# A change to a kernel

A Trainium2 kernel in Tile for eight cores. Each change is traced through the code before it is run; then its result is given, and at the end why.

## The inputs

From the reference program:

~~~python
kernel_name = 'mk_prb_d1_jaxref_r8_a4b6ab'
~~~

The reference program's inputs, by name, type and shape, before any split over the cores:

~~~text
L0_attn_hidden_states: bfloat16 [4, 256, 256]
L0_attn_w_qkv: bfloat16 [256, 8192]
L0_attn_w_z: bfloat16 [256, 4096]
L0_attn_w_b: bfloat16 [256, 32]
L0_attn_w_a: bfloat16 [256, 32]
L0_attn_w_out: bfloat16 [4096, 256]
L0_attn_conv_w: bfloat16 [8192, 4]
L0_attn_dt_bias: bfloat16 [32]
L0_attn_A_log: bfloat16 [32]
L0_attn_norm_weight: bfloat16 [128]
L0_ffn_router_w: bfloat16 [256, 8]
L0_ffn_w1: bfloat16 [8, 256, 1024]
L0_ffn_w2: bfloat16 [8, 512, 256]
L0_ffn_w_gate: bfloat16 [256, 1024]
L0_ffn_w_up: bfloat16 [256, 1024]
L0_ffn_w_down: bfloat16 [1024, 256]
~~~

## The kernel

This version passes the check below.

~~~python
import numpy as np
import ml_dtypes
import concourse.bass as bass
import concourse.tile as tile
from concourse import mybir
from concourse.kernels.custom_comms import mesh
A = mybir.AluOpType
AF = mybir.ActivationFunctionType
BF = mybir.dt.bfloat16
F32 = mybir.dt.float32
CORES = ("core_a", "core_b", "hbm")
def input_shard_spec():
    return {
        "L0_attn_w_z": (None, CORES),
        "L0_attn_w_b": (None, CORES),
        "L0_attn_w_a": (None, CORES),
        "L0_attn_w_out": (CORES, None),
        "L0_attn_dt_bias": (CORES,),
        "L0_attn_A_log": (CORES,),
        "L0_ffn_w1": (CORES, None, None),
        "L0_ffn_w2": (CORES, None, None),
        "L0_ffn_w_gate": (None, CORES),
        "L0_ffn_w_up": (None, CORES),
        "L0_ffn_w_down": (CORES, None),
    }
def bc(ap, axis, n):
    shape = list(ap.shape)
    shape[axis] = n
    return ap.broadcast_to(shape)
def _consts():
    p = np.arange(128)[:, None]
    f = np.arange(128)[None, :]
    ident = (p == f).astype(np.float32)
    sl = (p > f).astype(np.float32)
    u = (p <= f).astype(np.float32)
    c = np.arange(64)[None, :]
    q = p % 64
    ic = (q == c).astype(np.float32)
    bdn = np.where((c > q) & (c // 32 == q // 32), -1.0, 0.0)
    return np.concatenate([ident, sl, u, ic, bdn], axis=1).astype(ml_dtypes.bfloat16)
def kernel(tc: tile.TileContext, ins: dict, outs: list) -> None:
    nc = tc.nc
    V, S, P, T = nc.vector, nc.scalar, nc.gpsimd, nc.tensor
    out = outs[0]
    g = lambda n: ins["L0_" + n]
    x_in = g("attn_hidden_states")
    groups = [list(range(8))]
    cdram = nc.inline_tensor(_consts(), name="cmasks")
    low_np = (np.arange(8)[None, :] < np.arange(8)[:, None]).astype(ml_dtypes.bfloat16)
    lowdram = nc.inline_tensor(np.ascontiguousarray(low_np), name="lowmask")
    with tc.sbuf_pool(name="sb", bufs=1) as sb, tc.sbuf_pool(name="wk", bufs=2) as wk, \
            tc.psum_pool(name="pa", bufs=2) as pap, tc.psum_pool(name="pg", bufs=4) as pgp, \
            tc.psum_pool(name="pf", bufs=2) as pfp:
        def pa(dtype=F32):
            return pap.tile([128, 512 if dtype == F32 else 1024], dtype, name="pa", tag="pa")
        def pg(dtype=F32):
            return pgp.tile([128, 512 if dtype == F32 else 1024], dtype, name="pg", tag="pg")
        def pf(dtype=F32):
            return pfp.tile([128, 512 if dtype == F32 else 1024], dtype, name="pf", tag="pf")
        turn = [0]
        def evx():
            turn[0] += 1
            return "AADAD"[turn[0] % 5] == "A"
        def evac(e, out, in_):
            (S.copy if e else V.tensor_copy)(out=out, in_=in_)
        act_groups = [[]]
        def grouped(**kw):
            ins_ = S.activation(**kw).ins
            if len(act_groups) > 1:
                for e in act_groups[-2]:
                    tc.add_manual_dep(ins_, e.name, mybir.DependencyInfo(mybir.DependencyClass.NoSync, mybir.DependencyReason.DATA), reason="table order")
            act_groups[-1].append(ins_)
        def expln(**kw):
            grouped(**kw)
        def silu(out, in_):
            grouped(out=out, in_=in_, func=AF.Silu)
        last_wave = [None]
        bank = [0]
        def pw6():
            bank[0] += 1
            return (pa if bank[0] % 3 == 0 else pg)()
        def mmw(*a, **kw):
            last_wave[0] = T.matmul(*a, **kw).ins
        def evacn(e, out, in_):
            if e:
                S.activation(out=out, in_=in_, func=AF.Copy, scale=-1.0)
            else:
                V.tensor_scalar(out=out, in0=in_, scalar1=-1.0, scalar2=None, op0=A.mult)
        kt = lambda ap: ap.rearrange("(k p) c -> p k c", p=128)
        xs = sb.tile([128, 8, 256], BF, name="xs", tag="xs")
        xv = x_in[:, :, :].rearrange("b (h p) d -> p (b h) d", p=128)
        nc.sync.dma_start(out=xs[:, 0:4, :], in_=xv[:, 0:4, :])
        nc.scalar.dma_start(out=xs[:, 4:8, :], in_=xv[:, 4:8, :])
        cm = sb.tile([128, 512], BF, name="cm")
        nc.scalar.dma_start(out=cm[:], in_=cdram[:, :])
        ident, SL, U = cm[:, 0:128], cm[:, 128:256], cm[:, 256:384]
        IC, BDN = cm[:, 384:448], cm[:, 448:512]
        wsm = sb.tile([128, 2, 17], BF, name="wsm")
        dtA = sb.tile([128, 2, 4], BF, name="dtA")
        P.dma_start(out=dtA[:, 0, :], in_=bc(g("attn_dt_bias")[:].rearrange("(o c) -> o c", o=1), 0, 128))
        P.dma_start(out=dtA[:, 1, :], in_=bc(g("attn_A_log")[:].rearrange("(o c) -> o c", o=1), 0, 128))
        nc.sync.dma_start(out=wsm[:, :, 9:13], in_=kt(g("attn_w_a")[:, :]))
        nc.sync.dma_start(out=wsm[:, :, 13:17], in_=kt(g("attn_w_b")[:, :]))
        pid = nc.sync.partition_id()
        wqkv, cwd = g("attn_w_qkv"), g("attn_conv_w")
        wqk = sb.tile([128, 2, 2, 256], BF, name="wqk")
        wv_ = sb.tile([128, 2, 512], BF, name="wv_")
        cw = sb.tile([128, 8, 4], BF, name="cw")
        for q in range(2):
            nc.sync.dma_start(out=wqk[:, :, q, :], in_=kt(wqkv[:, bass.ds(pid * 256 + 2048 * q, 256)]))
        for q in range(2):
            nc.sync.dma_start(out=cw[:, 2 * q:2 * q + 2, :], in_=cwd[bass.ds(pid * 256 + 2048 * q, 256), :].rearrange("(t p) j -> p t j", p=128))
        nc.sync.dma_start(out=wsm[:, :, 0:8], in_=kt(g("ffn_router_w")[:, :]))
        nc.sync.dma_start(out=wsm[:, :, 8:9], in_=kt(g("ffn_router_w")[:, bass.ds(pid, 1)]))
        lowm = sb.tile([128, 8], BF, name="lowm")
        nc.sync.dma_start(out=lowm[:], in_=bc(lowdram[bass.ds(pid, 1), :], 0, 128))
        nc.sync.dma_start(out=wv_[:], in_=kt(wqkv[:, bass.ds(pid * 512 + 4096, 512)]))
        nc.sync.dma_start(out=cw[:, 4:8, :], in_=cwd[bass.ds(pid * 512 + 4096, 512), :].rearrange("(t p) j -> p t j", p=128))
        wz = sb.tile([128, 2, 512], BF, name="wz")
        nc.sync.dma_start(out=wz[:], in_=kt(g("attn_w_z")[:, :]))
        w1 = sb.tile([128, 2, 1024], BF, name="w1")
        nc.sync.dma_start(out=w1[:], in_=g("ffn_w1")[0, :, :].rearrange("(k p) c -> p k c", p=128))
        wga, wup = sb.tile([128, 2, 128], BF, name="wga"), sb.tile([128, 2, 128], BF, name="wup")
        nc.sync.dma_start(out=wga[:], in_=kt(g("ffn_w_gate")[:, :]))
        nc.sync.dma_start(out=wup[:], in_=kt(g("ffn_w_up")[:, :]))
        w2 = sb.tile([128, 4, 256], BF, name="w2")
        nc.sync.dma_start(out=w2[:], in_=g("ffn_w2")[0, :, :].rearrange("(k p) c -> p k c", p=128))
        wdn = sb.tile([128, 256], BF, name="wdn")
        nc.sync.dma_start(out=wdn[:], in_=g("ffn_w_down")[:, :])
        wo = sb.tile([128, 4, 256], BF, name="wo")
        nc.sync.dma_start(out=wo[:], in_=kt(g("attn_w_out")[:, :]))
        nw = sb.tile([128, 1], BF, name="nw")
        nc.sync.dma_start(out=nw[:], in_=g("attn_norm_weight")[:].rearrange("(p o) -> p o", o=1))
        xo = sb.tile([128, 2, 128], BF, name="xo")
        nc.sync.dma_start(out=xo[:], in_=x_in[:, :, :].rearrange("(b e) s d -> b s e d", e=2)[bass.ds(pid // 4, 1), bass.ds(((pid // 2) % 2) * 128, 128), :, bass.ds((pid % 2) * 128, 128)].rearrange("b p e d -> (b p) e d"))
        S.preload_act_table_set("natural_log_exp_and_others")
        ones = sb.tile([128, 128], BF, name="ones")
        V.memset(ones[:], 1.0)
        mhalf = sb.tile([128, 16], F32, name="mhalf")
        V.memset(mhalf[:], -0.5)
        phalf = sb.tile([128, 16], F32, name="phalf")
        V.memset(phalf[:], 0.5)
        mx = sb.tile([128, 8, 4, 260], BF, name="mx")
        V.memset(mx[:, :, :, 0:4], 0.0)
        TTF = [sb.tile([128, 4, 4, 128], BF, name=f"TTF{c}") for c in range(2)]
        warm = pa()
        for _ in range(12):
            T.matmul(warm[:].rearrange("p (h i) -> p h i", h=4), lhsT=ones[:], rhs=bc(ones[:].unsqueeze(1), 1, 4), start=True, stop=True)
        st = sb.tile([128, 8, 6], F32, name="st")
        mv = sb.tile([128, 8, 2], F32, name="mv")
        rstd = sb.tile([128, 8], F32, name="rstd")
        nmr = sb.tile([128, 8], F32, name="nmr")
        epsc = sb.tile([128, 1], F32, name="epsc")
        V.memset(epsc[:], 1e-5)
        xn = sb.tile([128, 8, 256], BF, name="xn", tag="xn")
        xrT = sb.tile([128, 2, 1024], BF, name="xrT", tag="xrT")
        xnT = sb.tile([128, 2, 1024], BF, name="xnT")
        for hf in range(2):
            for k in range(2):
                pt = pg(BF)
                for t in range(4):
                    T.transpose(pt[:, t * 128:(t + 1) * 128], xs[:, hf * 4 + t, k * 128:(k + 1) * 128], ident)
                S.copy(out=xrT[:, k, hf * 512:(hf + 1) * 512], in_=pt[:, 0:512])
        for hf in range(2):
            hs = slice(4 * hf, 4 * hf + 4)
            for t in range(4 * hf, 4 * hf + 4):
                V.bn_stats(out=st[:, t, :], in_=xs[:, t, :])
                V.bn_aggr(out=mv[:, t, :], in_=st[:, t, :])
            expln(out=rstd[:, hs], in_=mv[:, hs, 1], func=AF.Ln, bias=epsc[:])
            expln(out=rstd[:, hs], in_=rstd[:, hs], func=AF.Exp, scale=-0.5)
            V.scalar_tensor_tensor(out=nmr[:, hs], in0=mv[:, hs, 0], scalar=-1.0, in1=rstd[:, hs], op0=A.mult, op1=A.mult)
            for t in range(4 * hf, 4 * hf + 4):
                V.tensor_scalar(out=xn[:, t, :], in0=xs[:, t, :], scalar1=rstd[:, t:t + 1], scalar2=nmr[:, t:t + 1], op0=A.mult, op1=A.add)
            for k in range(2):
                pt = pg(BF)
                for t in range(4):
                    T.transpose(pt[:, t * 128:(t + 1) * 128], xn[:, hf * 4 + t, k * 128:(k + 1) * 128], ident)
                evac(k, xnT[:, k, hf * 512:(hf + 1) * 512], pt[:, 0:512])
        ps = pa()
        for t in range(8):
            for k in range(2):
                T.matmul(ps[:, t * 17:(t + 1) * 17], lhsT=xrT[:, k, t * 128:(t + 1) * 128], rhs=wsm[:, k, :], start=(k == 0), stop=(k == 1))
        cs_ps = pa()
        for k in range(2):
            T.matmul(cs_ps[:, 0:17], lhsT=ones[:], rhs=wsm[:, k, :], start=(k == 0), stop=(k == 1))
        cs = sb.tile([128, 17], F32, name="cs")
        V.tensor_copy(out=cs[:], in_=cs_ps[:, 0:17])
        pj = sb.tile([128, 8, 17], F32, name="pj")
        pj2 = sb.tile([128, 8, 17], F32, name="pj2")
        b8 = lambda ap, n: bc(ap.unsqueeze(2), 2, n)
        V.tensor_tensor(out=pj[:], in0=ps[:, 0:136].rearrange("p (t c) -> p t c", c=17), in1=b8(rstd[:], 17), op=A.mult)
        V.tensor_tensor(out=pj2[:], in0=b8(nmr[:], 17), in1=bc(cs[:].unsqueeze(1), 1, 8), op=A.mult)
        V.tensor_tensor(out=pj[:], in0=pj[:], in1=pj2[:], op=A.add)
        def proj(ct, mk=pf, flip=0):
            w = lambda k: wqk[:, k, ct // 2, (ct % 2) * 128:(ct % 2) * 128 + 128] if ct < 4 else wv_[:, k, (ct - 4) * 128:(ct - 3) * 128]
            for hf in range(2):
                pp = mk()
                for k in range(2):
                    T.matmul(pp[:], lhsT=w(k), rhs=xnT[:, k, hf * 512:(hf + 1) * 512], start=(k == 0), stop=(k == 1))
                evac((hf + flip) % 2, mx[:, ct, 2 * hf:2 * hf + 2, 4:260], pp[:].rearrange("p (b t) -> p b t", b=2))
        for c in range(2):
            P.memset(TTF[c][64:128, :, :, 0:64], 0.0)
        dg = sb.tile([128, 8, 4, 64], BF, name="dg", tag="dg")
        for c in range(8):
            P.tensor_tensor(out=dg[:, c, :, :], in0=bc(IC.unsqueeze(1), 1, 4), in1=bc(cw[:, c, :].unsqueeze(2), 2, 64), op=A.mult)
        for ct in (0, 2, 1, 3):
            proj(ct)
        ab = sb.tile([128, 2, 8, 4], F32, name="ab")
        aa = sb.tile([128, 8, 4], F32, name="aa")
        gg = sb.tile([128, 8, 4], F32, name="gg")
        g16 = sb.tile([128, 8, 4], BF, name="g16")
        lnb = sb.tile([128, 8, 4], BF, name="lnb")
        eA = sb.tile([128, 4], F32, name="eA")
        h8 = lambda ap: bc(ap.unsqueeze(1), 1, 8)
        expln(out=eA[:], in_=dtA[:, 1, :], func=AF.Exp)
        V.tensor_tensor(out=aa[:], in0=pj[:, :, 9:13], in1=h8(dtA[:, 0, :]), op=A.add)
        V.scalar_tensor_tensor(out=ab[:, 0], in0=aa[:], scalar=-1.0, in1=aa[:], op0=A.mult, op1=A.max)
        V.tensor_scalar(out=ab[:, 1], in0=pj[:, :, 13:17], scalar1=-80.0, scalar2=None, op0=A.max)
        expln(out=ab[:], in_=ab[:], func=AF.Exp, scale=-1.0)
        expln(out=ab[:], in_=ab[:], func=AF.Ln, bias=1.0)
        V.scalar_tensor_tensor(out=gg[:], in0=aa[:], scalar=0.0, in1=ab[:, 0], op0=A.max, op1=A.add)
        V.scalar_tensor_tensor(out=gg[:], in0=gg[:], scalar=-1.0, in1=h8(eA[:]), op0=A.mult, op1=A.mult)
        V.tensor_scalar(out=lnb[:], in0=ab[:, 1], scalar1=-1.0, scalar2=None, op0=A.mult)
        V.tensor_copy(out=g16[:], in_=gg[:])
        E = sb.tile([128, 8, 4, 128], BF, name="E")
        NA = sb.tile([128, 8, 4, 128], BF, name="NA")
        E21 = sb.tile([128, 4, 2, 4, 128], BF, name="E21")
        LO, HI = slice(0, 64), slice(64, 128)
        hv2 = (LO, HI)
        GB = sb.tile([128, 2, 4, 2, 64], BF, name="GB")
        gUc = [sb.tile([128, 4, 4, 128], BF, name="gU0", tag="xs"), sb.tile([128, 4, 4, 128], BF, name="gU1", tag="xn")]
        gU = lambda t: gUc[t % 2][:, t // 2]
        def decay(t):
            sg = pa()
            T.matmul(sg[:].rearrange("p (h i) -> p h i", h=4), lhsT=ident, rhs=bc(lnb[:, t, :].unsqueeze(2), 2, 128), start=True, stop=False)
            T.matmul(sg[:], lhsT=SL, rhs=gU(t).rearrange("p h i -> p (h i)"), start=False, stop=True)
            expln(out=E[:, t], in_=sg[:].rearrange("p (h i) -> p h i", h=4), func=AF.Exp)
        def decay21(b):
            sg = pa()
            T.matmul(sg[:].rearrange("p (h i) -> p h i", h=4), lhsT=SL, rhs=bc(g16[:, 2 * b, :].unsqueeze(2), 2, 128), start=True, stop=False)
            T.matmul(sg[:].rearrange("p (h i) -> p h i", h=4), lhsT=ident, rhs=bc(lnb[:, 2 * b, :].unsqueeze(2), 2, 128), start=False, stop=False)
            T.matmul(sg[:], lhsT=ones[:], rhs=gU(2 * b + 1).rearrange("p h i -> p (h i)"), start=False, stop=True)
            expln(out=E21[:, b, 0], in_=sg[:].rearrange("p (h i) -> p h i", h=4), func=AF.Exp)
        xnR = sb.tile([128, 2, 1024], BF, name="xnR")
        def route():
            rt1 = sb.tile([128, 8, 8], F32, name="rt1")
            rt2 = sb.tile([128, 8, 8], F32, name="rt2")
            own = bc(pj[:, :, 8:9], 2, 8)
            V.tensor_tensor(out=rt1[:], in0=pj[:, :, 0:8], in1=own, op=A.is_equal)
            V.tensor_tensor(out=rt1[:], in0=rt1[:], in1=h8(lowm[:]), op=A.mult)
            V.tensor_tensor(out=rt2[:], in0=pj[:, :, 0:8], in1=own, op=A.is_gt)
            V.tensor_tensor(out=rt1[:], in0=rt1[:], in1=rt2[:], op=A.add)
            rank = sb.tile([128, 8], F32, name="rank")
            V.tensor_reduce(out=rank[:], in_=rt1[:], axis=mybir.AxisListType.X, op=A.add)
            den = sb.tile([128, 8], F32, name="den")
            V.tensor_scalar(out=den[:], in0=d2[:, :, 0], scalar1=1.0, scalar2=None, op0=A.add)
            V.reciprocal(out=den[:], in_=den[:])
            V.scalar_tensor_tensor(out=rank[:], in0=rank[:], scalar=1.5, in1=d2[:, :, 1], op0=A.is_lt, op1=A.mult)
            V.tensor_tensor(out=rw[:], in0=rank[:], in1=den[:], op=A.mult)
            rwb = sb.tile([128, 1024], BF, name="rwb")
            for hf in range(2):
                pw = pf()
                for t in range(4):
                    T.matmul(pw[:, t * 128:(t + 1) * 128], lhsT=bc(rw[:, 4 * hf + t:4 * hf + t + 1], 1, 128), rhs=ident, start=True, stop=True)
                S.copy(out=rwb[:, hf * 512:(hf + 1) * 512], in_=pw[:])
                for k in range(2):
                    P.tensor_tensor(out=xnR[:, k, hf * 512:(hf + 1) * 512], in0=xnT[:, k, hf * 512:(hf + 1) * 512], in1=rwb[:, hf * 512:(hf + 1) * 512], op=A.mult)
        rw = sb.tile([128, 8], BF, name="rw")
        m8 = sb.tile([128, 8, 8], F32, name="m8")
        for t in range(8):
            V.max(out=m8[:, t, :], in_=pj[:, t, 0:8])
        d2 = sb.tile([128, 8, 2], F32, name="d2")
        V.tensor_tensor(out=d2[:, :, 0], in0=m8[:, :, 1], in1=m8[:, :, 0], op=A.subtract)
        V.tensor_tensor(out=d2[:, :, 1], in0=pj[:, :, 8], in1=m8[:, :, 0], op=A.subtract)
        expln(out=d2[:], in_=d2[:], func=AF.Exp)
        route()
        act_groups.append([])
        KQ = sb.tile([128, 2, 2, 2, 512], BF, name="KQ", tag="KQ")
        sq = sb.tile([128, 2, 2, 2, 512], BF, name="sq", tag="sq")
        def conv_kq(kh, kq):
                ct = (1 - kq) * 2 + kh
                pc = [pg(), pg()]
                for j in range(4):
                    for a in range(2):
                        for th in range(2):
                            T.matmul(pc[a][hv2[th], :].rearrange("p (b t) -> p b t", b=2), lhsT=dg[hv2[a], ct, j, :], rhs=mx[hv2[a], ct, 2 * th:2 * th + 2, 1 + j:257 + j], start=(j == 0), stop=(j == 3), tile_position=(64 * a, 64 * th))
                for a in range(2):
                    silu(out=KQ[:, kh, kq, a, :], in_=pc[a][:])
                V.tensor_tensor(out=sq[:, kh, kq], in0=KQ[:, kh, kq], in1=KQ[:, kh, kq], op=A.mult)
        with tc.high_priority(offset=120):
            for kh in range(2):
                for kq in range(2):
                    conv_kq(kh, kq)
        pss = [pg(), pg()]
        for kh in range(2):
            for kq in range(2):
                for bl in range(2):
                    for c in range(2):
                        col = ((bl * 2 + c) * 2 + kh) * 2 + kq
                        o = bl * 256 + c * 128
                        for a in range(2):
                            for th in range(2):
                                T.matmul(pss[th][:, col:col + 1], lhsT=sq[hv2[th], kh, kq, a, o:o + 128], rhs=ones[hv2[th], 0:1], start=(a == 0), stop=(a == 1), tile_position=(64 * th, 0))
        ssq = sb.tile([128, 4, 2, 2, 2], F32, name="ssq")
        for th in range(2):
            V.tensor_scalar(out=ssq[:, 2 * th:2 * th + 2].rearrange("p b c k q -> p (b c k q)"), in0=pss[th][:, 0:16], scalar1=1e-6, scalar2=None, op0=A.add)
        rk2 = sb.tile([128, 4, 2, 2], F32, name="rk2")
        V.reciprocal(out=rk2[:], in_=ssq[:, :, :, :, 0])
        rki = sb.tile([128, 4, 2, 2], F32, name="rki")
        rqc = sb.tile([128, 4, 2, 2], F32, name="rqc")
        for t in (1, 5, 3, 7):
            P.tensor_tensor(out=gU(t), in0=bc(U.unsqueeze(1), 1, 4), in1=bc(g16[:, t, :].unsqueeze(2), 2, 128), op=A.mult)
        act_groups.append([])
        G1 = sb.tile([128, 4, 2, 2, 256], BF, name="G1")
        G2 = sb.tile([128, 4, 2, 2, 128], BF, name="G2")
        XTA = [sb.tile([128, 4, 2, 2, 64], BF, name=f"XTA{c}") for c in range(2)]
        def gscale(e, out, in_, sc):
            if e:
                S.activation(out=out, in_=in_, func=AF.Copy, scale=sc)
            else:
                V.tensor_scalar(out=out, in0=in_, scalar1=sc, scalar2=None, op0=A.mult)
        def gram(bl, c):
            n = 256 if c == 0 else 128
            G = G1 if c == 0 else G2
            o = bl * 256 + c * 128
            for kh in range(2):
                pp = [pg(), pg()]
                pv = [p_[:, 0:2 * n].rearrange("p (q t) -> p q t", q=2) for p_ in pp]
                for a in range(2):
                    for th in range(2):
                        T.matmul(pv[th], lhsT=KQ[hv2[th], kh, 0, a, o:o + 128], rhs=KQ[hv2[th], kh, :, a, o:o + n], start=(a == 0), stop=(a == 1), tile_position=(64 * th, 0))
                for th in range(2):
                    b = 2 * th + bl
                    gscale((kh + th) % 2, G[:, b, kh], pv[th], rk2[:, b, c, kh:kh + 1])
            for hv in hv2:
                for b in (bl, bl + 2):
                    V.tensor_tensor(out=GB[hv, c, b], in0=G[hv, b, :, 0, hv], in1=bc(BDN[hv, :].unsqueeze(1), 1, 2), op=A.mult)
        def xta(bl, c):
            for b in (bl, bl + 2):
                for hv in hv2:
                    V.tensor_tensor(out=XTA[c][hv, b], in0=bc(GB[hv, c, b].unsqueeze(2), 2, 2), in1=E[hv, 2 * b + c, :, hv].rearrange("p (s m) j -> p s m j", s=2), op=A.mult)
        km = lambda ap: ap.rearrange("p (k m) i -> p k m i", k=2)
        def np_(t, q, e):
            b, c = t // 2, t % 2
            src = G1[:, b, :, q, 0:128] if c == 0 else G2[:, b, :, q, :]
            if q:
                e.tensor_tensor(out=src, in0=src, in1=bc(U.unsqueeze(1), 1, 2), op=A.mult)
            e.tensor_tensor(out=km((E if q else NA)[:, t]), in0=bc(src.unsqueeze(2), 2, 2), in1=km(E[:, t]), op=A.mult)
        def np21(b):
            for q in (1, 0):
                P.tensor_tensor(out=km(E21[:, b, q]), in0=bc(G1[:, b, :, q:q + 1, 128:256], 2, 2), in1=km(E21[:, b, 0]), op=A.mult)
        vv = sb.tile([128, 8, 4, 128], BF, name="vv")
        vs = vv
        zs = sb.tile([128, 8, 512], BF, name="zs")
        act = sb.tile([128, 5, 1024], BF, name="act")
        def vconv(b):
            pc = [pf(), pf()]
            for c in range(2):
                for h in range(4):
                    o = (c * 4 + h) * 64
                    for j in range(4):
                        for a in range(2):
                            T.matmul(pc[a][:, o:o + 64], lhsT=mx[hv2[a], 4 + h, b, c * 128 + 1 + j:c * 128 + 129 + j], rhs=dg[hv2[a], 4 + h, j, :], start=(j == 0), stop=(j == 3), tile_position=(64 * a, 0))
            for a in range(2):
                silu(out=vv[:, 2 * b:2 * b + 2, :, 64 * a:64 * a + 64], in_=pc[a][:].rearrange("p (c h x) -> p c h x", c=2, h=4))
            for t in (2 * b, 2 * b + 1):
                for kh in range(2):
                    V.tensor_scalar(out=vs[:, t, 2 * kh:2 * kh + 2, :], in0=vv[:, t, 2 * kh:2 * kh + 2, :], scalar1=rki[:, t // 2, t % 2, kh:kh + 1], scalar2=None, op0=A.mult)
        def zproj(t):
            pz = pf()
            for k in range(2):
                T.matmul(pz[:], lhsT=xnT[:, k, t * 128:(t + 1) * 128], rhs=wz[:, k, :], start=(k == 0), stop=(k == 1))
            silu(out=zs[:, t, :], in_=pz[:])
        def glu(i, hf, mk, mk2):
            tk = slice(hf * 512, hf * 512 + 512)
            pgt = mk()
            for k in range(2):
                lw = w1[:, k, i * 128:(i + 1) * 128] if i < 4 else wga[:, k, :]
                m_ = T.matmul(pgt[:], lhsT=lw, rhs=xnT[:, k, tk], start=(k == 0), stop=(k == 1)).ins
                if k == 0 and last_wave[0] is not None:
                    tc.add_manual_dep(m_, last_wave[0].name, mybir.DependencyInfo(mybir.DependencyClass.NoSync, mybir.DependencyReason.DATA), reason="fill behind a wave stage")
            sgl = wk.tile([128, 512], BF, name="sgl", tag="sgl")
            silu(out=sgl[:], in_=pgt[:])
            pu = mk2()
            for k in range(2):
                lw = w1[:, k, 512 + i * 128:512 + (i + 1) * 128] if i < 4 else wup[:, k, :]
                T.matmul(pu[:], lhsT=lw, rhs=(xnR if i < 4 else xnT)[:, k, tk], start=(k == 0), stop=(k == 1))
            V.tensor_tensor(out=act[:, i, tk], in0=pu[:], in1=sgl[:], op=A.mult)
        wos = sb.tile([128, 4, 256], BF, name="wos")
        nwf = sb.tile([128, 1], F32, name="nwf")
        def prep():
            V.tensor_scalar(out=rqc[:], in0=ssq[:, :, :, :, 1], scalar1=1.28e-4, scalar2=None, op0=A.mult)
            V.tensor_copy(out=nwf[:], in_=nw[:])
            V.tensor_scalar(out=wos[:], in0=wo[:], scalar1=nwf[:, 0:1], scalar2=None, op0=A.mult)
        def lv0(c, p, st_):
            B0 = st_["B0"]
            ps_ = [pw6(), pw6()]
            pv = [x[:].rearrange("p (b m x) -> p b m x", b=2, m=2) for x in ps_]
            for bi in range(2):
                b = p + 2 * bi
                for i in range(2):
                    for r in range(2):
                        mmw(pv[r][hv2[i], bi, :, 0:64], lhsT=IC[hv2[r], :], rhs=XTA[c][hv2[r], b, i, :, :], start=True, stop=True, tile_position=(64 * r, 64 * i))
                for m in range(2):
                    for i in range(2):
                        for r in range(2):
                            mmw(pv[r][hv2[i], bi, m, 64:128], lhsT=XTA[c][hv2[r], b, i, m, :], rhs=IC[hv2[r], :], start=True, stop=True, tile_position=(64 * r, 64 * i))
            for r in range(2):
                evac(evx(), B0[:, p::2, r], pv[r])
        def lv1(c, b, st_):
            B0, A1 = st_["B0"], st_["A1"]
            ps_ = [pw6(), pw6()]
            pv = [x[:, 0:384].rearrange("p (m x) -> p m x", m=2) for x in ps_]
            tiles = [(i, r) for i in range(2) for r in range(2)]
            go = lambda i, r, o, **kw: mmw(o, start=kw.pop("start", True), stop=True, tile_position=(64 * r, 64 * i), skip_group_check=True, **kw)
            for i, r in tiles:
                go(i, r, pv[r][hv2[i], :, 64:128], lhsT=IC[hv2[r], :], rhs=B0[hv2[r], b, i, :, 0:64])
            for i, r in tiles:
                go(i, r, pv[r][hv2[i], :, 64:128], lhsT=IC[hv2[r], :], rhs=bc(IC[hv2[r], :].unsqueeze(1), 1, 2), start=False)
            for m in range(2):
                for i, r in tiles:
                    go(i, r, pv[r][hv2[i], m, 0:64], lhsT=B0[hv2[r], b, i, m, 64:128], rhs=B0[hv2[r], b, i, m, 0:64])
                for i, r in tiles:
                    go(i, r, pv[r][hv2[i], m, 128:192], lhsT=B0[hv2[r], b, i, m, 0:64], rhs=B0[hv2[r], b, i, m, 64:128])
            for r in range(2):
                evac(evx(), A1[:, b, r], pv[r])
        def lvg(c, b, src, dst):
            ps_ = [pw6(), pw6()]
            pv = [x[:, 0:384].rearrange("p (m x) -> p m x", m=2) for x in ps_]
            tiles = [(i, r) for i in range(2) for r in range(2)]
            go = lambda i, r, o, **kw: mmw(o, start=kw.pop("start", True), stop=True, tile_position=(64 * r, 64 * i), skip_group_check=True, **kw)
            for m in range(2):
                for i, r in tiles:
                    s_ = src[hv2[r], b, i, m, :]
                    go(i, r, pv[r][hv2[i], m, 0:128], lhsT=s_[:, 128:192], rhs=s_[:, 0:128])
                for i, r in tiles:
                    s_ = src[hv2[r], b, i, m, :]
                    go(i, r, pv[r][hv2[i], m, 128:192], lhsT=s_[:, 0:64], rhs=s_[:, 128:192])
            for i, r in tiles:
                go(i, r, pv[r][hv2[i], :, 64:128], lhsT=IC[hv2[r], :], rhs=src[hv2[r], b, i, :, 64:128], start=False)
            for r in range(2):
                evac(evx(), dst[:, b, r], pv[r])
        def lv4(c, p, st_):
            A3, B4 = st_["A3"], st_["B4"]
            ps_ = [pw6(), pw6()]
            pv = [x[:].rearrange("p (b m x) -> p b m x", b=2, m=2) for x in ps_]
            tiles = [(i, r) for i in range(2) for r in range(2)]
            go = lambda i, r, o, **kw: mmw(o, start=kw.pop("start", True), stop=True, tile_position=(64 * r, 64 * i), skip_group_check=True, **kw)
            for bi in range(2):
                b = p + 2 * bi
                for m in range(2):
                    for i, r in tiles:
                        s_ = A3[hv2[r], b, i, m, :]
                        go(i, r, pv[r][hv2[i], bi, m, 0:64], lhsT=s_[:, 128:192], rhs=s_[:, 64:128])
                    for i, r in tiles:
                        s_ = A3[hv2[r], b, i, m, :]
                        go(i, r, pv[r][hv2[i], bi, m, 64:128], lhsT=s_[:, 0:64], rhs=s_[:, 128:192])
                for i, r in tiles:
                    go(i, r, pv[r][hv2[i], bi, :, 0:64], lhsT=IC[hv2[r], :], rhs=A3[hv2[r], b, i, :, 64:128], start=False)
                for i, r in tiles:
                    go(i, r, pv[r][hv2[i], bi, :, 64:128], lhsT=IC[hv2[r], :], rhs=bc(IC[hv2[r], :].unsqueeze(1), 1, 2), start=False)
            for r in range(2):
                evac(evx(), B4[:, p::2, r], pv[r])
        def lv5(c, p, st_):
            B4, TS = st_["B4"], st_["TS"]
            ps_ = [pw6(), pw6()]
            pv = [x[:].rearrange("p (b m x) -> p b m x", b=2, m=2) for x in ps_]
            for bi in range(2):
                b = p + 2 * bi
                for m in range(2):
                    for z in range(2):
                        for i in range(2):
                            for r in range(2):
                                tt, xi = B4[hv2[r], b, i, m, 0:64], B4[hv2[r], b, i, m, 64:128]
                                mmw(pv[r][hv2[i], bi, m, 64 * z:64 * z + 64], lhsT=tt if z else xi, rhs=xi if z else tt, start=True, stop=True, tile_position=(64 * r, 64 * i))
            for r in range(2):
                bs, hs = slice(p, 4, 2), slice(2 * r, 2 * r + 2)
                e_ = evx()
                evac(e_, TS[:, bs, hs, :], pv[r][:, :, :, 64:128])
                evac(e_, TTF[c][LO, bs, hs, 0:64], pv[r][LO, :, :, 0:64])
                evac(e_, TTF[c][HI, bs, hs, 64:128], pv[r][HI, :, :, 0:64])
        def mrg1(c, p, st_):
            TS, W = st_["TS"], st_["W"]
            bs = slice(p, 4, 2)
            for a in range(2):
                r0, r1 = slice(64 * a, 64 * a + 32), slice(64 * a + 32, 64 * a + 64)
                ps_ = pw6()
                pv = ps_[:, 0:256].rearrange("p (b h x) -> p b h x", b=2, h=4)
                for bi in range(2):
                    for h in range(4):
                        b = p + 2 * bi
                        mmw(pv[r1, bi, h, :], lhsT=NA[r0, 2 * b + c, h, r1], rhs=TS[r0, b, h, 0:32], start=True, stop=True, tile_position=(64 * a, 64 * a + 32))
                evacn(a, W[r1, bs], pv[r1])
        def mrg2(c, p, st_):
            TS, W = st_["TS"], st_["W"]
            bs = slice(p, 4, 2)
            for a in range(2):
                r0, r1 = slice(64 * a, 64 * a + 32), slice(64 * a + 32, 64 * a + 64)
                ps_ = pw6()
                pv = ps_[:, 0:256].rearrange("p (b h x) -> p b h x", b=2, h=4)
                if a == 0:
                    ps3 = pw6()
                    pv3 = ps3[:, 0:256].rearrange("p (b h x) -> p b h x", b=2, h=4)
                for bi in range(2):
                    for h in range(4):
                        b = p + 2 * bi
                        if a == 0:
                            mmw(pv3[r1, bi, h, :], lhsT=TTF[c][r1, b, h, r1], rhs=W[r1, b, h, :], start=True, stop=True, tile_position=(32, 32))
                        mmw(pv[r0, bi, h, :], lhsT=W[r1, b, h, :], rhs=TTF[c][r1, b, h, r1], start=True, stop=True, tile_position=(64 * a + 32, 64 * a))
                if a == 0:
                    evac(1, TS[r1, bs, :, 0:32], pv3[r1])
                evac(0, TTF[c][r0, bs, :, r1], pv[r0])
        def mrg3(c, p, st_):
            TS, W6 = st_["TS"], st_["W6"]
            ps_ = pw6()
            pv = ps_[:].rearrange("p (b h x) -> p b h x", b=2, h=4)
            for bi in range(2):
                for h in range(4):
                    b = p + 2 * bi
                    mmw(pv[HI, bi, h, :], lhsT=NA[LO, 2 * b + c, h, HI], rhs=TS[LO, b, h, :], start=True, stop=True, tile_position=(0, 64))
            evacn(p, W6[HI, p::2], pv[HI])
        def mrg4(c, p, st_):
            W6 = st_["W6"]
            ps_ = pw6()
            pv = ps_[:].rearrange("p (b h x) -> p b h x", b=2, h=4)
            for bi in range(2):
                for h in range(4):
                    b = p + 2 * bi
                    mmw(pv[LO, bi, h, :], lhsT=W6[HI, b, h, :], rhs=TTF[c][HI, b, h, HI], start=True, stop=True, tile_position=(64, 0))
            evac(1 - p, TTF[c][LO, p::2, :, HI], pv[LO])
        def wave_tiles(c):
            mk = lambda n, sh: sb.tile([128, 4] + sh, BF, name=f"{n}_{c}", tag="sq" if n == "A1" else n)
            return {"B0": mk("B0", [2, 2, 128]), "A1": mk("A1", [2, 2, 192]), "B2": mk("B2", [2, 2, 192]), "A3": mk("A3", [2, 2, 192]),
                    "B4": mk("B4", [2, 2, 128]), "TS": mk(f"TS{c}", [4, 64]), "W": mk(f"W{c}", [4, 32]), "W6": mk(f"W6{c}", [4, 64])}
        def each(f, c, *a):
            return lambda: [f(c, b, *a) for b in ((0, 2, 1, 3) if f in (lv1, lvg) else (0, 1))]
        def stages(c, st_):
            return [each(lv0, c, st_), each(lv1, c, st_), each(lvg, c, st_["A1"], st_["B2"]), each(lvg, c, st_["B2"], st_["A3"])] + \
                [each(f, c, st_) for f in (lv4, lv5, mrg1, mrg2, mrg3, mrg4)]
        part = sb.tile([128, 2, 4, 256], BF, name="part", tag="xrT")
        Y = sb.tile([128, 8, 4, 128], BF, name="Y", tag="KQ")
        R1 = sb.tile([128, 4, 4, 128], BF, name="R1")
        po_, rr_, og_ = {}, {}, {}
        def ysolve(t, mk):
            b, c = t // 2, t % 2
            py = mk()
            rhs = vs[:, t] if c == 0 else R1[:, b]
            for h in range(4):
                T.matmul(py[:, h * 128:(h + 1) * 128], lhsT=TTF[c][:, b, h, :], rhs=rhs[:, h, :], start=True, stop=True)
            evac(b % 2, Y[:, t].rearrange("p h c -> p (h c)"), py[:])
        def cross(b, mk):
            px = mk()
            for h in range(4):
                T.matmul(px[:, h * 128:(h + 1) * 128], lhsT=E21[:, b, 0, h, :], rhs=Y[:, 2 * b, h, :], start=True, stop=True)
            V.tensor_tensor(out=R1[:, b].rearrange("p h c -> p (h c)"), in0=vs[:, 2 * b + 1].rearrange("p h c -> p (h c)"), in1=px[:], op=A.subtract)
        def ocalc(t, mk):
            b, c = t // 2, t % 2
            po = mk()
            po_[t] = po
            for h in range(4):
                hs = slice(h * 128, (h + 1) * 128)
                T.matmul(po[:, hs], lhsT=E[:, t, h, :], rhs=Y[:, t, h, :], start=True, stop=(c == 0))
                if c == 1:
                    T.matmul(po[:, hs], lhsT=E21[:, b, 1, h, :], rhs=Y[:, 2 * b, h, :], start=False, stop=True)
            ss = wk.tile([128, 4], F32, name="ss", tag="ss", bufs=4)
            junk = wk.tile([128, 128], BF, name="junk", tag="junk")
            for h in range(4):
                S.activation(out=junk[:], in_=po[:, h * 128:(h + 1) * 128], func=AF.Square, accum_out=ss[:, h:h + 1])
            rr = wk.tile([128, 2, 2], F32, name="rr", tag="rr", bufs=4)
            V.scalar_tensor_tensor(out=rr[:], in0=ss[:].rearrange("p (k h) -> p k h", k=2), scalar=1.0 / 128, in1=bc(rqc[:, b, c, :].unsqueeze(2), 2, 2), op0=A.mult, op1=A.add)
            r = wk.tile([128, 4], F32, name="r", tag="r", bufs=4)
            P.tensor_tensor(out=r[:], in0=rr[:].rearrange("p k h -> p (k h)"), in1=mhalf[:, 0:4], op=A.pow)
            rr_[t] = r
        def ogate(t):
            og = zs[:, t, :]
            for h in range(4):
                hs = slice(h * 128, (h + 1) * 128)
                V.scalar_tensor_tensor(out=og[:, hs], in0=po_[t][:, hs], scalar=rr_[t][:, h:h + 1], in1=zs[:, t, hs], op0=A.mult, op1=A.mult)
            og_[t] = og
        def oproj(t, mk, mk2):
            pt = mk(BF)
            for h in range(4):
                T.transpose(pt[:, h * 128:(h + 1) * 128], og_[t][:, h * 128:(h + 1) * 128], ident)
            oT = wk.tile([128, 512], BF, name="oT", tag="oT", bufs=2)
            S.copy(out=oT[:], in_=pt[:, 0:512])
            tk = slice(t * 128, (t + 1) * 128)
            pr = mk2()
            for i in range(5):
                T.matmul(pr[:, 0:256], lhsT=act[:, i, tk], rhs=w2[:, i, :] if i < 4 else wdn[:], start=(i == 0), stop=False)
            for h in range(4):
                T.matmul(pr[:, 0:256], lhsT=oT[:, h * 128:(h + 1) * 128], rhs=wos[:, h, :], start=False, stop=(h == 3))
            evac(t % 2, part[:, t // 2 % 2, t // 4 * 2 + t % 2, :], pr[:, 0:256])
        def exchange(e):
            parts = sb.tile([128, 8, 128], BF, name=f"parts{e}")
            every = sb.tile([128, 8, 128], BF, name=f"every{e}")
            fin = sb.tile([128, 128], BF, name=f"fin{e}")
            mesh.tile_mesh_alltoall_device(tc, parts[:], part[:, e].rearrange("p t (s c) -> p (t s) c", s=2), "R p S c -> S p R c", replica_groups=groups)
            pq = pa()
            T.matmul(pq[:, 0:128], lhsT=ident, rhs=xo[:, e, :], start=True, stop=False)
            for r in range(8):
                T.matmul(pq[:, 0:128], lhsT=ident, rhs=parts[:, r, :], start=False, stop=(r == 7))
            V.tensor_copy(out=fin[:], in_=pq[:, 0:128])
            mesh.tile_mesh_allgather_device(tc, every[:], fin[:], "R p c -> S p R c", replica_groups=groups)
            for b2 in range(2):
                (nc.scalar if e and b2 else nc.sync).dma_start(out=out[2 * b2 + e, :, :].rearrange("(c p) d -> p c d", p=128), in_=every[:, 4 * b2:4 * b2 + 4].rearrange("p (c s) x -> p c (s x)", s=2))
        for bl in range(2):
            gram(bl, 0)
        for t in (0, 4, 2, 6):
            for h in range(4):
                V.tensor_scalar(out=gU(t)[:, h, :], in0=U, scalar1=gg[:, t, h:h + 1], scalar2=None, op0=A.mult)
            decay(t)
        for bl in range(2):
            xta(bl, 0)
        sg0 = stages(0, wave_tiles(0))
        sg1 = stages(1, wave_tiles(1))
        sg0[0]()
        sg0[1]()
        for t in (1, 5, 3, 7):
            decay(t)
            decay21(t // 2)
        act_groups.append([])
        for bl in range(2):
            gram(bl, 1)
            xta(bl, 1)
        for t in (0, 4, 2, 6, 1, 5, 3, 7):
            np_(t, 0, P)
        P.tensor_tensor(out=rki[:], in0=ssq[:, :, :, :, 0], in1=phalf[:].rearrange("p (b c k) -> p b c k", b=4, c=2), op=A.pow)
        g_ = lambda i, hf: lambda: glu(i, hf, pf, pf)
        v_ = lambda b: lambda: vconv(b)
        z_ = lambda *ts: lambda: [zproj(t) for t in ts]
        p_ = lambda *hs: lambda: [proj(4 + h, pf, h) for h in hs]
        fill = [[p_(0, 1)], [p_(2, 3)], [z_(0, 1), g_(4, 0)], [z_(4, 5), g_(4, 1)], [z_(2, 3), g_(0, 0)], [z_(6, 7), g_(0, 1)], [v_(0), g_(1, 0)], [v_(2)], [v_(1)], [v_(3), g_(1, 1)]]
        for i in range(2, 12):
            if i < 6 or i > 7:
                sg0[i if i < 6 else i - 2]()
            sg1[i - 2]()
            for f in fill[i - 2]:
                f()
        prep()
        for t in (0, 4, 2, 6, 1, 5, 3, 7):
            np_(t, 1, P)
        for e, late in ((0, [(2, 0), (2, 1)]), (1, [(3, 0), (3, 1)])):
            bs = (e, e + 2)
            for b in bs:
                ysolve(2 * b, pw6)
                np21(b)
            for b in bs:
                cross(b, pw6)
            for b in bs:
                ysolve(2 * b + 1, pw6)
            for c in range(2):
                for b in bs:
                    ocalc(2 * b + c, pw6)
                    ogate(2 * b + c)
            for u in late:
                glu(*u, pf, pf)
        for e in range(2):
            for t in (2 * e, 2 * e + 4, 2 * e + 1, 2 * e + 5):
                oproj(t, pa, pf)
            exchange(e)
~~~

## The check

Each version is built for the chip and then run in the instruction-level simulator with its race detector on. The run must end, and the outputs must be finite and agree with the reference within bounds. A version can fail by a data race, a semaphore race, a deadlock, NaN or inf, wrong values, a read of memory that it has not written, or a refusal by the build. The simulator fills memory that was never written with NaN and refuses most reads of bytes that still belong to an earlier tile. Tile gives a tile its slot at its first write; tiles of one tag take their slots in the order in which the code first writes them, while other ready work may be reordered; a deadlock over slots is found when the kernel is built.

## Change 1, to the kernel above

~~~diff
--- before.py
+++ after.py
@@ -617,11 +617,15 @@
         sg0[1]()
         for t in (1, 5, 3, 7):
             decay(t)
-            decay21(t // 2)
+        sg0[2]()
+        gram(0, 1)
+        xta(0, 1)
+        sg0[3]()
+        gram(1, 1)
+        xta(1, 1)
+        for b in (0, 2, 1, 3):
+            decay21(b)
         act_groups.append([])
-        for bl in range(2):
-            gram(bl, 1)
-            xta(bl, 1)
         for t in (0, 4, 2, 6, 1, 5, 3, 7):
             np_(t, 0, P)
         P.tensor_tensor(out=rki[:], in0=ssq[:, :, :, :, 0], in1=phalf[:].rearrange("p (b c k) -> p b c k", b=4, c=2), op=A.pow)
@@ -629,23 +633,26 @@
         v_ = lambda b: lambda: vconv(b)
         z_ = lambda *ts: lambda: [zproj(t) for t in ts]
         p_ = lambda *hs: lambda: [proj(4 + h, pf, h) for h in hs]
-        fill = [[p_(0, 1)], [p_(2, 3)], [z_(0, 1), g_(4, 0)], [z_(4, 5), g_(4, 1)], [z_(2, 3), g_(0, 0)], [z_(6, 7), g_(0, 1)], [v_(0), g_(1, 0)], [v_(2)], [v_(1)], [v_(3), g_(1, 1)]]
-        for i in range(2, 12):
-            if i < 6 or i > 7:
-                sg0[i if i < 6 else i - 2]()
-            sg1[i - 2]()
-            for f in fill[i - 2]:
+        p_ = lambda *hs: lambda: [proj(4 + h, pf, h) for h in hs]
+        order = (0, 2, 1, 3)
+        fill = [[p_(0, 1)], [p_(2, 3)], [v_(0)], [v_(2), z_(0, 1)], [v_(1), z_(4, 5)], [v_(3), z_(2, 3)], [z_(6, 7), g_(4, 0)], [g_(4, 1), g_(0, 0)], [g_(0, 1)], [g_(1, 0), g_(1, 1)]]
+        for k in range(10):
+            if k + 4 < 10:
+                sg0[k + 4]()
+            sg1[k]()
+            for f in fill[k]:
                 f()
+            if k == 5:
+                for b in order:
+                    ysolve(2 * b, pw6)
+                    np21(b)
+                for b in order:
+                    cross(b, pw6)
         prep()
         for t in (0, 4, 2, 6, 1, 5, 3, 7):
             np_(t, 1, P)
         for e, late in ((0, [(2, 0), (2, 1)]), (1, [(3, 0), (3, 1)])):
             bs = (e, e + 2)
-            for b in bs:
-                ysolve(2 * b, pw6)
-                np21(b)
-            for b in bs:
-                cross(b, pw6)
             for b in bs:
                 ysolve(2 * b + 1, pw6)
             for c in range(2):
~~~

### Trace

1. The diff in order.
- Hunk 1a: `decay21(t // 2)` leaves the `decay` loop. It is now called for b = 0, 2, 1, 3 after the gram work (PSUM tag `pa`, reads `g16`, `lnb`, `gU`, writes `E21[:, b, 0]`).
- Hunk 1b: `sg0[2]()` and `sg0[3]()` move ahead of the loop and interleave with `gram(0,1)`, `xta(0,1)`, `gram(1,1)`, `xta(1,1)` (tags `pg`, `pa`, `sq`, `B2`, `A3`; `G2`, `GB`, `XTA[1]`).
- Hunk 2a: `p_` is defined twice and `order` is new. `fill` is permuted, and the loop becomes k = 0..9 with `sg0[k + 4]` and `sg1[k]`.
- Hunk 2b: at `k == 5`, `ysolve(2b)`, `np21(b)` and `cross(b)` run for all four b (`Y` tag `KQ`, `E21`, `R1`).
- Hunk 2c: the same calls leave the `e` loop.

2. Does every stage still run once, in order? Before the loop: sg0[0], [1], [2], [3]. Trip k=0 runs sg0[4] and sg1[0]; k=3 runs sg0[7] and sg1[3]; k=5 runs sg0[9] and sg1[5]; k=6..9 run only sg1[6..9]. That is ten stages of each chain in ascending order. Chain 0 ends with `mrg4` at k=5.

3. Do the shared stage tags survive the new spacing? `sb` has `bufs=1`, and both chains use tags `B0`, `sq` (for A1), `B2`, `A3`, `B4`. A cycle would need an earlier tile to be read or written at or after the later tile's first write.
- B0_0 is last read in sg0[1], before the loop; B0_1 is first written in sg1[0] at k=0.
- A1_0 is last read in sg0[2]; A1_1 is written at k=1. The older `sq` tile was last read by the `pss` matmuls, ahead of A1_0.
- B2_0 is last read in sg0[3]; B2_1 is written at k=2.
- A3_0 is last read by `lv4` at k=0; A3_1 is written at k=3.
- B4_0 is last read by `lv5` at k=1; B4_1 is written at k=4.
TS, W and W6 carry c in their tags. Every old tile is finished in code order before the new one begins.

4. `Y` now starts at k=5 instead of after the loop, and shares tag `KQ` with tile KQ. Readers of KQ are the `sq` product and `gram`; the last is `gram(1, 1)`, before the loop. Y's first write, `evac(b % 2, Y[:, t]...)`, comes later, so the slot can pass over.

5. Are the inputs of `gram(bl,1)`, `xta(bl,1)` and `sg1[0]` ready? `xta(0,1)` reads `E[hv, 2b+1]` for b = 0, 2, that is t = 1, 5; the `decay` loop over (1, 5, 3, 7) precedes it. `xta(1,1)` reads t = 3, 7 from the same loop. `GB[hv, 1, b]` comes from the `gram` call just before. `lv0(1, p)` reads XTA[1] for b = p and p+2 at k=0, after both calls. Each producer stands above its reader.

6. Does the later `decay21` break anything? Its operand `gU(2 * b + 1)` is `gUc[1][:, b]`, written on P earlier and not rewritten. `lnb`, `g16`, `SL` and `ones` are constant by then. Its exps still go into the list that exists before `act_groups.append([])`, so the later silus still order behind them. The exps order behind the conv silus above them. No edge points from an earlier instruction to a later one. The first reader of E21 is `np21` at k=5.

7. `ysolve(2b)` at k=5: is `vs` complete for all four b? `p_(0, 1)` and `p_(2, 3)` at k=0, 1 fill `mx[:, 4:8]`. `v_(0)` at k=2, `v_(2)` at k=3, `v_(1)` at k=4 and `v_(3)` at k=5 follow, and the fill loop runs before `if k == 5`. vconv scales by `rki`, written by the P pow before the loop. So `vs[:, 0..7]` is written; `cross` reads `vs[:, 2 * b + 1]`, also covered.

8. Is `TTF[0]` whole? The block [64:128, 0:64] is zeroed by `P.memset`; `lv5` at k=1 writes the two diagonal blocks, `mrg2` at k=3 patches inside them, and `mrg4` at k=5 writes `[LO, p::2, :, HI]` for p = 0 and 1. `sg0[k + 4]()` comes before the k=5 block. Tile tracks that read-after-write, and chain 1 touches only TTF[1].

9. `np21` now comes before `np_(t, 1, P)`. For t even, `np_` with q=1 rewrites `G1[:, b, :, 1, 0:128]` in place, while `np21` reads columns 128:256. The column ranges do not meet, so values are the same in either order. Inside `np21`, q=1 reads `E21[:, b, 0]` before q=0 overwrites it; it is called once per b, so the factor is not applied twice. `cross` then reads `E21[:, b, 0]` and `ocalc` reads `E21[:, b, 1]`, both after np21.
   `np_(t, 1)` also overwrites `E[:, t]`; it stays after the loop, and neither `ysolve` nor `cross` reads E.

10. `R1` is written for all b at k=5 and read by `ysolve(2 * b + 1)` after the loop, once sg1[9] at k=9 has finished TTF[1]. R1 has all four b planes, so b = 0, 2, 1, 3 do not alias.

11. PSUM slots: can `pw6` calls from the moved work clog `pa` (2) or `pg` (4)? A stage holds two tiles, or three in `mrg2`, and evacuates them before the next stage; `ysolve` and `cross` hold one. `gram` holds two `pg`, `decay21` one `pa`. In code order every tile is drained before a successor needs its slot. The bank counter only shifts which pool is drawn. Row tiles r keep separate tiles through `ps_ = [pw6(), pw6()]`, and the Trainium skill warns of a PSUM collision between row tiles only when they share a bank.

12. Fill completeness: z covers 0,1,4,5,2,3,6,7; g covers (4,0), (4,1), (0,0), (0,1), (1,0), (1,1), and the late glus bring (2,·) and (3,·). `act[:, 0..4]` and `zs` are full before `oproj` and `ogate`. In `glu`, `last_wave[0]` names a matmul already traced, so the manual edge points backwards; ysolve uses `T.matmul` and does not alter it. The pf pool serves `glu` and `vconv` two at a time. The repeated `p_` is the same lambda.

13. Operands: no new tile, shape or engine. `np21` on P reads only SBUF, as needed since GpSimd cannot access PSUM. `cross` has one PSUM input on V. The arithmetic per element is the same, apart from which engine evacuates.

14. Weighing: no fault was found. The riskiest new access is the early `ysolve(2 * b, pw6)`, which needs TTF[0], `vs[:, 2 * b]` for all four b and the KQ slot at k=5. It is closed by `sg0[k + 4]()` reaching `mrg4` on that trip, `v_(3)` in `fill[5]`, and the last KQ read in `gram(1, 1)`. What remains is scheduler behaviour not visible in the printed lines. The forecast is a pass.

Verdict before the run: it passes the check (chance of passing: 88 in 100).

### Result

The version passed the check.

## Why change 1 passed

A near version read memory that it had not written, or went out of bounds:

~~~text
concourse.bass_interp.WorkerFailure: Worker process crashed during simulation: 1 (exit code 1), 2 (exit code 1), 3 (exit code 1), 4 (exit code 1), 5 (exit code 1), 6 (exit code 1), 7 (exit code 1), 8 (exit code 1)
Worker 1 raised RuntimeError: Attempt to read data for sbuf tensor act_570 (id: 74) accessed memory that's uninitialized
(The other workers' errors are in this exception's `raised`, and on stderr.)
~~~

From that version to this one:

~~~diff
--- before.py
+++ after.py
@@ -618,9 +618,13 @@
         for t in (1, 5, 3, 7):
             decay(t)
-            decay21(t // 2)
+        sg0[2]()
+        gram(0, 1)
+        xta(0, 1)
+        sg0[3]()
+        gram(1, 1)
+        xta(1, 1)
+        for b in (0, 2, 1, 3):
+            decay21(b)
         act_groups.append([])
-        for bl in range(2):
-            gram(bl, 1)
-            xta(bl, 1)
         for t in (0, 4, 2, 6, 1, 5, 3, 7):
             np_(t, 0, P)
@@ -630,11 +634,19 @@
         z_ = lambda *ts: lambda: [zproj(t) for t in ts]
         p_ = lambda *hs: lambda: [proj(4 + h, pf, h) for h in hs]
-        fill = [[p_(0, 1)], [p_(2, 3)], [z_(0, 1), g_(4, 0)], [z_(4, 5), g_(4, 1)], [v_(0)], [v_(2), z_(2, 3)], [v_(1), z_(6, 7)], [v_(3), g_(0, 0)], [g_(0, 1)], [g_(1, 0)], [g_(1, 1)]]
-        for i in range(2, 12):
-            if i < 10:
-                sg0[i]()
-            sg1[i - 2]()
-            for f in fill[i - 2]:
+        p_ = lambda *hs: lambda: [proj(4 + h, pf, h) for h in hs]
+        order = (0, 2, 1, 3)
+        fill = [[p_(0, 1)], [p_(2, 3)], [v_(0)], [v_(2), z_(0, 1)], [v_(1), z_(4, 5)], [v_(3), z_(2, 3)], [z_(6, 7), g_(4, 0)], [g_(4, 1), g_(0, 0)], [g_(0, 1)], [g_(1, 0), g_(1, 1)]]
+        for k in range(10):
+            if k + 4 < 10:
+                sg0[k + 4]()
+            sg1[k]()
+            for f in fill[k]:
                 f()
+            if k == 5:
+                for b in order:
+                    ysolve(2 * b, pw6)
+                    np21(b)
+                for b in order:
+                    cross(b, pw6)
         prep()
         for t in (0, 4, 2, 6, 1, 5, 3, 7):
@@ -642,9 +654,4 @@
         for e, late in ((0, [(2, 0), (2, 1)]), (1, [(3, 0), (3, 1)])):
             bs = (e, e + 2)
-            for b in bs:
-                ysolve(2 * b, pw6)
-                np21(b)
-            for b in bs:
-                cross(b, pw6)
             for b in bs:
                 ysolve(2 * b + 1, pw6)
~~~

The place most easily broken is the rewritten fill schedule. `act` is written only by `glu`, and `oproj` reads all five planes through `lhsT=act[:, i, tk]`, so each (i, half) pair must be called once.

Here `for k in range(10)` meets a `fill` of ten entries, and the last, `[g_(1, 0), g_(1, 1)]`, holds both calls for plane 1. With `g_(4, ·)`, `g_(0, ·)` and the `late` calls for planes 2 and 3, all ten pairs are written.

The near version listed eleven entries, ending `[g_(1, 0)], [g_(1, 1)]`, but `for i in range(2, 12)` used `fill[i - 2]`, indices 0 to 9. `g_(1, 1)` never ran, so `act[:, 1, 512:1024]` had no writer. Reads for t = 4 to 7 fall there; in code order the first is t = 4, columns 512:640. The message names `act_570` as uninitialized; it does not print the columns, but indices 0 to 9 and the `late` calls write every other (plane, half) pair, so only that slice was left unwritten. The rule comes from the check: memory never written must as a rule not be read.

The early `ysolve` is sound too: at k = 5 `sg0[9]` and `v_(3)` precede it.

On a chip. No chip run of this version is shown, and a pass in the simulator leaves that open.

The trace in hindsight. The forecast was right. Step 12 decided it: it listed every z and g call and the late ones, among them `g_(1, 1)`, the one call that the near version lists but never runs. It did not compare the length of `fill` with the trip count, which is the comparison that catches the near version; step 2 ran k = 0..9. One false statement, step 11: "or three in `mrg2`". A call allocates three tiles in all, but `a == 0` holds two, evacuated by its two `evac` calls before `a == 1` takes one, so two is the most held in code order. The pass settles, for the simulator, the open doubt about slots and scheduler behaviour in step 14. No step rested on left-out lines.

To carry over. When a schedule list driven by a fixed-range loop is rearranged, compare its length with the trip count and tick off every (plane, half) call against the buffer's later reads.
